# A change to a kernel

A Trainium2 kernel in raw Bass. Each change is traced through the code before it is run; then its result is given, and at the end why.

## The inputs

The reference program's inputs, by name, type and shape:

~~~text
L0_attn_x: float32 [2, 2048, 256]
L0_attn_W_w: float32 [768, 256]
L0_attn_W_b: float32 [768]
L0_attn_proj_w: float32 [256, 256]
L0_attn_proj_b: float32 [256]
L0_attn_ln_g: float32 [256]
L0_attn_ln_b: float32 [256]
L0_attn_rpb: float32 [1023, 16]
L0_ffn_W_Q: float32 [256, 256]
L0_ffn_W_K: float32 [256, 256]
L0_ffn_W_O: float32 [256, 256]
L0_ffn_W_inv: float32 [256, 256]
L0_ffn_V_fwd: float32 [8, 256, 64]
L0_ffn_W_fwd: float32 [8, 256, 64]
L0_ffn_U_fwd: float32 [8, 256, 64]
L0_ffn_b_fwd: float32 [8, 256]
L0_ffn_V_inv: float32 [8, 256, 64]
L0_ffn_W_inv_exp: float32 [8, 256, 64]
L0_ffn_U_inv: float32 [8, 256, 64]
L0_ffn_b_inv: float32 [8, 256]
L0_ffn_router_w1: float32 [256, 256]
L0_ffn_router_b1: float32 [256]
L0_ffn_router_w2: float32 [8, 256]
L0_ffn_router_b2: float32 [8]
L0_ffn_alpha_bi: float32 []
L0_ffn_expert_bias: float32 [8]
L1_attn_log_A: float32 [256, 16]
L1_attn_D_skip: float32 [256]
L1_attn_dt_bias: float32 [256]
L1_attn_W_dt: float32 [256, 256]
L1_attn_b_dt: float32 [256]
L1_attn_W_B: float32 [4096, 256]
L1_attn_b_B: float32 [4096]
L1_attn_W_C: float32 [4096, 256]
L1_attn_b_C: float32 [4096]
L1_ffn_wg1: float32 [256, 64]
L1_ffn_bg1: float32 [64]
L1_ffn_wg2: float32 [64, 40]
L1_ffn_bg2: float32 [40]
L1_ffn_We: float32 [20, 256, 256]
L1_ffn_be: float32 [20, 256]
~~~

## The kernel

This version passes the check below. Parts that the changes do not touch are left out, as marked.

~~~python
from contextlib import ExitStack
import concourse.bass as bass
import concourse.mybir as mybir
ALU = mybir.AluOpType
ACT = mybir.ActivationFunctionType
AX = mybir.AxisListType.X
F32 = mybir.dt.float32
BF16 = mybir.dt.bfloat16
F32R = mybir.dt.float32r
U32 = mybir.dt.uint32
P = 128
B, S, D = 2, 2048, 256
NTOK = B * S
KT = D // P
CH = 512
NCH = NTOK // CH
TPC = CH // P
NT = NTOK // P
TB = S // P
# ... lines 20 to 29 left out
        self.eng, self.sem, self.base, self.n = eng, sem, 0, 0
# ... lines 31 to 45 left out
def after(eng, sem, value):
    if not isinstance(value, int) or value > 0:
        eng.wait_ge(sem, value)
class Space:
# ... lines 50 to 53 left out
    def psum(self, name, shape, dt=F32):
        return self.ctx.enter_context(self.nc.psum_tensor(f"{self.prefix}_{name}", shape, dt))
    def sem(self, name):
        return self.nc.alloc_semaphore(f"{self.prefix}_{name}")
class Region:
    def __init__(self, whole):
        self.whole, self.at = whole[:].rearrange("p k n -> p (k n)"), 0
# ... lines 61 to 68 left out
def phase_qkv(nc, t):
    t.halves = nc.dram_tensor("qk_halves", (2, 2, D, NTOK), F32).ap()
    t.halves5 = t.halves.rearrange("s a (h r) n -> s a h r n", r=HD)
    with nc.cleanup_on_exit(), ExitStack() as ctx:
        sp = Space(nc, ctx, "qkv")
# ... lines 74 to 83 left out
        qk_ps = sp.psum("qk_ps", [P, 4, CH])
        v_ps = sp.psum("v_ps", [P, 4, CH])
# ... lines 86 to 160 left out
        def _(eng):
# ... lines 162 to 167 left out
            step(nc.vector.tensor_scalar(tab[:, 0, 0:RPB], tab[:, 0, 0:RPB], clamped[:, 0:1], float(HD), ALU.subtract, ALU.mult))
            step(nc.vector.tensor_scalar(tab[:, 1, P:P + RPB], tab[:, 1, P:P + RPB], clamped[:, 0:1], float(HD), ALU.subtract, ALU.mult))
# ... lines 170 to 178 left out
                        eng.wait_ge(high_ready, 4 * c + m + 1)
                        if m == 0:
                            eng.wait_ge(stored[s], 64 * i + START)
                        nc.vector.scalar_tensor_tensor(out=low[s][:, m], in0=qk_ps[:, m], scalar=bqk[:, m:m + 1],
                                                       in1=high[s][:, m].bitcast(F32), op0=ALU.add,
                                                       op1=ALU.subtract).then_inc(low_ready, 1)
                        eng.wait_ge(low_ready, 4 * c + m + 1)
                        eng.sem_inc(qk_turns, 1)
                    for j in range(TPC):
                        eng.wait_ge(v_ready, 4 * c + j + 1)
                        nc.vector.tensor_tensor(t.v_sb[:, ds(c * TPC + j, 1), :], v_ps[:, j, 0:D].unsqueeze(1),
                                                bv[:].unsqueeze(1), ALU.add).then_inc(v_turns, 1)
FAR = 8
PAIRS = H
ROWS = 1 + 3 * HD
WIN = 8 * P + P // 2
HALF = TB // 2
RING = 3
GROUPS_OF_KEYS = ((8, 9), (10, 11), (0,), (1,), (2,), (3,), (4, 12), (5, 13), (6, 14), (7, 15))
FAR_LAST = {(0,): (0, 2, 1, 3), (1,): (0, 2, 1, 3), (2,): (0, 2, 1, 3), (3,): (0, 2, 1, 3),
            (4, 12): (0, 2, 1, 3), (5, 13): (0, 2, 1, 3), (6, 14): (0, 2, 1, 3), (7, 15): (0, 2, 1, 3)}
def scored(keys):
    pieces = [(J, c) for J in keys for c in range(J // TPC, S // CH)]
    return [pieces[n] for n in FAR_LAST.get(keys, range(len(pieces)))]
SCORED = [scored(keys) for keys in GROUPS_OF_KEYS]
SEARCHED = [(I, g) for I in reversed(range(TB)) for g in range(I // TPC + 1)]
STEPS, SLOTS = len(SCORED), 4
NP2 = 2 * STEPS * SLOTS
def search_turns():
    turns, at = {}, 0
    for p in range(-1, PAIRS + 1):
        for step in range(STEPS):
            for x in range(SLOTS):
                if p < PAIRS - 1:
                    for b in range(2):
                        turns["max", p + 1, SLOTS * step + x, b] = at
                        at += 1
                if (step, x) == (0, 2) and 0 <= p < PAIRS:
                    turns["row", p, 0] = at
                    at += 1
                if (step, x) == (7, 2) and p < PAIRS - 1:
                    turns["row", p + 1, 1] = at
                    at += 1
                if step == 1 and x in (1, 3) and p > 0:
                    turns["out", p - 1, x // 2] = at
# ... lines 224 to 229 stand in the diff
        stage = [sp.sb(f"stage_{n}", [P, S]) for n in "qk"]
        qs = [sp.sb(f"qs{s}", [P, S], F32R) for s in range(3)]
        ks = [sp.sb(f"ks{s}", [P, S], F32R) for s in range(3)]
        mrow = sp.sb("mrow", [P, S])
        near = [sp.sb(f"near{s}", [P, WIN], BF16) for s in range(2)]
        far = [sp.sb(f"far{s}", [P, 3, WIN], BF16) for s in range(2)]
        prob = Region(t.dt_sb)(2, 2, S)
        vst = [[sp.sb(f"vst{s}{b}", [P, TB, 32]) for b in range(2)] for s in range(2)]
        partmax = sp.sb("partmax", [P, 2, TB, 4])
        mx = [sp.sb(f"mx{n}", [P, 2, HALF]) for n in range(2)]
        mxT = [sp.sb(f"mxT{n}", [2 * HALF, P]) for n in range(2)]
        oT = [sp.sb(f"oT{b}", [P, CH]) for b in range(2)]
        rsum = sp.sb("rsum", [P, 4, 4])
# ... lines 243 to 250 stand in the diff
        near_loaded = [sp.sem(f"near_loaded{s}") for s in range(2)]
        far_loaded = [sp.sem(f"far_loaded{s}") for s in range(2)]
        s1_ready, s1_read = sp.sem("s1_ready"), sp.sem("s1_read")
        s2_ready, s2_read = sp.sem("s2_ready"), sp.sem("s2_read")
        mx_ready = sp.sem("mx_ready")
        mrow_loaded = [sp.sem(f"mrow_loaded{n}") for n in range(2)]
        row_ready = sp.sem("row_ready")
        vst_ready = sp.sem("vst_ready")
        summed = sp.sem("summed")
        oT_ready = sp.sem("oT_ready")
        rsum_ready = sp.sem("rsum_ready")
        pool_set = sp.sem("pool_set")
        block = ctx.enter_context(nc.Block())
        def window(part, h):
            at = t.tables[part, ds(h, 1), 0:1]
            return bass.AP(tensor=at.tensor, offset=at.offset, ap=[[1, P // 2], [1, WIN]])
        def half(b, rows=P // 2):
            return slice(b * P // 2, b * P // 2 + rows)
        def last_search(p, I0):
            x = max(n for n, (I, _) in enumerate(SEARCHED) if I >= I0)
# ... lines 271 to 281 stand in the diff
                    for b in range(2):
                        for r, part in enumerate(parts):
                            lo = b * P // 2 + 1 + r * HD
                            eng.dma_start(stage[n][lo:lo + HD, :], t.halves5[n, part, h, :, b * S:(b + 1) * S]).then_inc(stage_loaded, 16)
            def load_near(h):
                if h >= 2:
                    eng.wait_ge(s1_ready, last_search(h - 2, 0))
                for r in range(2):
                    eng.dma_start(near[h % 2][half(r), :], window(0, h)).then_inc(near_loaded[h % 2], 16)
            def load_far(h):
                after(eng, s2_ready, NP2 * (h - 1))
                for r in range(2):
                    for part in range(3):
                        eng.dma_start(far[h % 2][half(r), part], window(1 + part, h)).then_inc(far_loaded[h % 2], 16)
            def store_max(p, n):
                eng.wait_ge(s1_read, S1_AT["row", p, n] + 1)
                after(eng, row_ready, 4 * p if n == 0 else 4 * p - 2)
                for b in range(2):
                    eng.dma_start(mrow[b * P // 2:b * P // 2 + 1, n * S // 2:(n + 1) * S // 2],
# ... lines 301 to 308 stand in the diff
                store_max(p, 0)
                if p + 2 < PAIRS:
                    load_stack(p + 2)
                if p + 1 < PAIRS:
                    load_far(p + 1)
                if p + 2 < PAIRS:
                    load_near(p + 2)
                if p + 1 < PAIRS:
                    store_max(p + 1, 1)
# ... lines 318 to 327 stand in the diff
                    step(nc.gpsimd.memset(vst[s][b][:, :, HD + 1:32], 0.0))
            def round_stack(p):
                eng.wait_ge(stage_loaded, 192 * (p + 1))
                after(eng, s2_ready, NP2 * (p - 2))
                for n, dst in enumerate((ks, qs)):
                    nc.gpsimd.tensor_copy(dst[p % 3][0:P // 2 + ROWS, :], stage[1 - n][0:P // 2 + ROWS, :]).then_inc(stack_ready, 1)
                    eng.wait_ge(stack_ready, 2 * p + n + 1)
            def gather_values(p):
                after(eng, summed, 2 * STEPS * (p - 1))
                for b in range(2):
                    nc.gpsimd.tensor_copy(vst[p % 2][b][:, :, 0:HD],
                                          t.v_sb[:, b * TB:(b + 1) * TB, p * HD:(p + 1) * HD]).then_inc(vst_ready, 1)
                    eng.wait_ge(vst_ready, 2 * p + b + 1)
            def place_max(p, n):
                eng.wait_ge(mrow_loaded[n], 32 * (p + 1))
                for b in range(2):
                    row, cols = slice(b * P // 2, b * P // 2 + 1), slice(n * S // 2, (n + 1) * S // 2)
                    nc.gpsimd.tensor_copy(qs[p % 3][row, cols], mrow[row, cols]).then_inc(row_ready, 1)
                    eng.wait_ge(row_ready, 4 * p + 3 - 2 * n + b)
            round_stack(0)
            gather_values(0)
            round_stack(1)
            place_max(0, 1)
            for p in range(PAIRS):
                place_max(p, 0)
                if p + 2 < PAIRS:
                    round_stack(p + 2)
                if p + 1 < PAIRS:
                    gather_values(p + 1)
                    place_max(p + 1, 1)
        @block.tensor
# ... lines 359 to 372 stand in the diff
                    if not (has_near or has_mask):
                        mm.then_inc(s1_ready, 1)
                for s in range(2 if has_near else 0):
                    at = 15 * P - I * P + lo + s * P // 2
                    for b in range(2):
                        mm = nc.tensor.matmul(bank[b][:, 0:near_hi - lo], squares_b[half(b), s, 1], near[p % 2][half(b), at:at + near_hi - lo],
                                              start=False, stop=s == 1 and not has_mask)
                        if s == 1 and not has_mask:
                            mm.then_inc(s1_ready, 1)
                for s in range(2 if has_mask else 0):
                    for b in range(2):
                        mm = nc.tensor.matmul(bank[b][:, I * P - lo:hi - lo], squares_b[half(b), s, 0], squares_b[half(b), s, 2],
                                              start=False, stop=s == 1)
                        if s == 1:
                            mm.then_inc(s1_ready, 1)
            def score(p, step, x):
                J, c = SCORED[step][x]
                lo, hi = max(J * P, c * CH), (c + 1) * CH
                far_lo = max(lo, (J + FAR) * P)
                has_far, has_mask = far_lo < hi, lo == J * P
# ... lines 393 to 398 stand in the diff
                    if not (has_far or has_mask):
                        mm.then_inc(s2_ready, 1)
                for n in range(6 if has_far else 0):
                    part, s = n // 2, n % 2
                    at = far_lo - (J + FAR) * P + s * P // 2
                    for b in range(2):
                        mm = nc.tensor.matmul(bank[b][:, far_lo - lo:hi - lo], squares_b[half(b), s, 1],
                                              far[p % 2][half(b), part, at:at + hi - far_lo], start=False, stop=n == 5 and not has_mask)
                        if n == 5 and not has_mask:
                            mm.then_inc(s2_ready, 1)
                for s in range(2 if has_mask else 0):
                    for b in range(2):
                        mm = nc.tensor.matmul(bank[b][:, 0:P], squares_b[half(b), s, 0], squares_b[half(b), s, 3], start=False, stop=s == 1)
                        if s == 1:
                            mm.then_inc(s2_ready, 1)
            def sums(p, step, turn):
                if turn == 0:
                    eng.wait_ge(s2_read, NP2 * p + 2 * SLOTS * (step + 1))
                if step == 0 and turn == 0:
                    eng.wait_ge(vst_ready, 2 * p + 2)
                    after(eng, oT_ready, 2 * p)
                keys = GROUPS_OF_KEYS[step]
                for b in range(2):
                    for x, (J, c) in enumerate(SCORED[step]):
                        if len(keys) == 1:
                            first = b == 0
                        elif keys[1] - keys[0] == 1:
                            first = J == keys[0]
                        else:
                            first = (J == keys[0]) == (b == 0)
                        if first != (turn == 0):
                            continue
                        g = c if b == 0 else 3 - c
                        lo = max(J * P - c * CH, 0)
                        mm = nc.tensor.matmul(o_ps[32 * g:32 * g + 32, b, lo:CH], vst[p % 2][b][:, J, :],
                                              prob[:, b, step % 2, x * CH + lo:(x + 1) * CH],
                                              start=J == (8 if c >= 2 else 0), stop=J == (3, 7, 7, 15 if b == 0 else 7)[c])
                mm.then_inc(summed, 1)
# ... lines 437 to 450 stand in the diff
                    eng.wait_ge(stack_ready, 2 * p + 4)
                    eng.wait_ge(near_loaded[(p + 1) % 2], 32 * ((p + 1) // 2 + 1))
                for step in range(STEPS):
                    if 0 <= p < PAIRS and step in (0, 2):
                        eng.wait_ge(row_ready, 4 * p + 2 + step)
                        eng.wait_ge(far_loaded[p % 2], 96 * (p // 2 + 1))
                    for x in range(SLOTS):
                        if 0 <= p < PAIRS:
                            score(p, step, x)
                        if p + 1 < PAIRS:
                            search(p + 1, SLOTS * step + x)
                        if x in (0, 2) and p >= 0:
                            if step > 0 and p < PAIRS:
                                sums(p, step - 1, x // 2)
                            if step == 0 and p > 0:
                                sums(p - 1, STEPS - 1, x // 2)
                        if (step, x) == (0, 2) and 0 <= p < PAIRS:
                            turn_max(p, 0)
                        if (step, x) == (7, 2) and p + 1 < PAIRS:
                            turn_max(p + 1, 1)
                        if step == 1 and x in (1, 3) and p > 0:
                            turn_out(p - 1, x // 2)
        @block.scalar
        def _(eng):
            def exponential(p, step, x, b):
                J, c = SCORED[step][x]
                lo = max(J * P - c * CH, 0)
                turn = NP2 * p + 2 * (SLOTS * step + x) + b
                if x == 0 and b == 0:
                    after(eng, summed, 2 * (STEPS * p + step - 1))
                eng.wait_ge(s2_ready, turn + 1)
                nc.scalar.activation(prob[:, b, step % 2, x * CH + lo:(x + 1) * CH], s2[:, turn % RING, 0:CH - lo],
                                     ACT.Exp, scale=1.0 / HD).then_inc(s2_read, 1)
            def copy_out(p):
                eng.wait_ge(summed, 2 * STEPS * (p + 1))
                for b in range(2):
                    if p > 0:
                        eng.wait_ge(s1_ready, S1_AT["out", p - 1, b] + 1)
                    nc.scalar.copy(oT[b][:], o_ps[:, b]).then_inc(oT_ready, 1)
            for p in range(PAIRS):
                for step in range(STEPS):
                    for x in range(SLOTS):
                        for b in range(2):
                            exponential(p, step, x, b)
                        if (step, x) == (0, 3) and p > 0:
                            copy_out(p - 1)
# ... lines 497 to 502 stand in the diff
            nc.vector.tensor_copy(squares_b[:], squares[:]).then_inc(const_cast, 1)
            def largest(p, x, b):
                I, g = SEARCHED[x]
# ... lines 506 to 512 stand in the diff
                    eng.wait_ge(s1_ready, S1_AT["row", p - 1, n] + 1)
                nc.vector.tensor_reduce(mx[n][:], partmax[:, :, HALF * n:HALF * n + HALF, :], AX, ALU.max).then_inc(mx_ready, 1)
            def negate(p, n):
# ... lines 516 to 526 stand in the diff
                eng.wait_ge(rsum_ready, 2 * p + b + 1)
                if b == 0:
                    nc.vector.tensor_tensor(out, view[:, :, :, 0:HD], rsum[:].unsqueeze(3).to_broadcast([P, 4, TPC, HD]),
                                            ALU.mult).then_inc(s1_read, 1)
                else:
                    for g in range(4):
                        ins = nc.vector.tensor_tensor(out[:, 3 - g], view[:, g, :, 0:HD],
                                                      rsum[:, g].unsqueeze(2).to_broadcast([P, TPC, HD]), ALU.mult)
                    ins.then_inc(s1_read, 1)
            for p in range(-1, PAIRS + 1):
                for step in range(STEPS):
                    for x in range(SLOTS):
                        if p + 1 < PAIRS:
                            for b in range(2):
                                largest(p + 1, SLOTS * step + x, b)
                            if SLOTS * step + x == SLOTS * 7 - 1:
                                collect(p + 1, 1)
                        if (step, x) == (0, 2) and 0 <= p < PAIRS:
                            negate(p, 0)
                        if (step, x) == (7, 2) and p + 1 < PAIRS:
                            negate(p + 1, 1)
                        if step == 1 and x in (1, 3) and p > 0:
                            normalise(p - 1, x // 2)
                if p + 1 < PAIRS:
                    collect(p + 1, 0)
def place_folded(t):
    in_z, in_dt = Region(t.z_sb), Region(t.dt_sb)
    t.folded = [in_z(KT, D), in_z(KT, D), in_z(KT, D), in_z(2, KT, WF), in_z(2, KT, KR), in_z(KT, D),
                in_z(KT, NSP * NW), in_dt(2, KT, KR), in_dt(KT, D)]
    t.folded_from = [t.wq, t.wk, t.winv, t.vq, t.vk, t.wo, t.bffn, t.u, t.w_dt]
def phase_project(nc, t):
    with nc.cleanup_on_exit(), ExitStack() as ctx:
        sp = Space(nc, ctx, "prj")
        wp = sp.sb("wp", [P, KT, D])
        pb, gain, shift = sp.sb("pb", [P, D]), sp.sb("gain", [P, D]), sp.sb("shift", [P, D])
        ident = sp.sb("ident", [P, P])
        keep = sp.sb("keep", [P, NCH])
        eps = sp.sb("eps", [P, 1])
        ones = sp.sb("ones", [P, CH])
        o = sp.sb("o", [P, TPC, D])
        x = sp.sb("x", [P, TPC, D])
        xp = sp.sb("xp", [P, TPC, D])
        xl = sp.sb("xl", [P, TPC, D])
        oT = sp.sb("oT", [P, 2, KT, P])
        y = sp.sb("y", [P, TPC, D])
# ... lines 572 to 580 left out
        oT_ps = sp.psum("oT_ps", [P, 2, CH])
        y_ps = sp.psum("y_ps", [P, TPC, CH])
        xT_ps = sp.psum("xT_ps", [P, KT, CH])
        const_loaded, pool_set = sp.sem("const_loaded"), sp.sem("pool_set")
# ... lines 585 to 598 left out
        def _(eng):
# ... lines 600 to 602 left out
            for dst, src in ((wp, t.wproj), (pb, t.bproj), (gain, t.ln_g), (shift, t.ln_b), (ident, t.ident), (keep, t.keep)):
                eng.dma_start(dst[:], src).then_inc(const_loaded, 16)
            def load(c):
                after(eng, o_used, c)
                eng.dma_start(o[:], t.o_sb[:, ds(c * TPC, TPC), :]).then_inc(o_loaded, 16)
                after(eng, biased, 2 * c)
# ... lines 609 to 625 left out
            after(eng, folded_loaded, 16 * len(t.folded))
# ... lines 627 to 629 left out
        def _(eng):
            step = Steps(eng, pool_set)
# ... lines 632 to 634 left out
            eng.wait_ge(const_loaded, 96)
# ... lines 636 to 644 left out
        def _(eng):
            eng.wait_ge(const_loaded, 96)
            def project(c):
                eng.wait_ge(o_loaded, 16 * c + 16)
                for j in range(TPC + 1):
                    if j < TPC:
                        after(eng, oT_ready, TPC * c + j - 1)
                        for k in range(KT):
                            mm = nc.tensor.transpose(oT_ps[:, j % 2, k * P:(k + 1) * P], o[:, j, k * P:(k + 1) * P], ident[:])
# ... lines 654 to 657 left out
                    if j > 0:
                        eng.wait_ge(oT_ready, TPC * c + j)
                        after(eng, y_used, TPC * (c - 1) + j + START)
                        for k in range(KT):
                            nc.tensor.matmul(y_ps[:, j - 1, 0:D], oT[:, (j - 1) % 2, k], wp[:, k], start=k == 0, stop=False)
                        if j == 1:
                            eng.wait_ge(biased, 2 * c + 1)
                        mm = nc.tensor.matmul(y_ps[:, j - 1, 0:D], ident[:], xp[:, j - 1], start=False, stop=True)
                        mm.then_inc(y_ready, 1)
            def turn(c):
                eng.wait_ge(x1_ready, c + 1)
                for k in range(KT):
                    eng.wait_ge(xT_ready, KT * c + START)
                    for j in range(TPC):
                        mm = nc.tensor.transpose(xT_ps[:, k, j * P:(j + 1) * P], x1[:, j, k * P:(k + 1) * P], ident[:])
# ... lines 673 to 675 left out
            with eng.Fori(0, NCH - 2) as i:
                turn(i)
                project(i + 2)
            turn(NCH - 2)
            turn(NCH - 1)
        @block.scalar
        def _(eng):
            eng.sem_inc(xT_ready, START)
            eng.wait_ge(pool_set, 3)
            def copy_o(c):
                for j in range(TPC):
                    eng.wait_ge(oT_ps_ready, TPC * c + j + 1)
                    after(eng, y_ready, TPC * c + j - 1 + START)
                    nc.scalar.copy(oT[:, j % 2], oT_ps[:, j % 2, 0:D].rearrange("p (k q) -> p k q", k=KT)).then_inc(oT_ready, 1)
# ... lines 690 to 699 left out
            def write_x1(c):
                eng.wait_ge(shift_ready, c + 1)
                eng.wait_ge(x1_stored, 16 * c + START)
                after(eng, xT_ps_ready, KT * c)
# ... lines 704 to 723 left out
        def _(eng):
# ... lines 725 to 729 left out
            eng.wait_ge(const_loaded, 96)
            eng.wait_ge(pool_set, 3)
# ... lines 732 to 743 left out
            def inner_norm(c):
                eng.wait_ge(std_ready, 2 * c + 1)
                step(nc.vector.reciprocal(rstd[:, 0], std[:, 0]))
                after(eng, x1_ready, c)
                for j in range(TPC):
                    nc.vector.scalar_tensor_tensor(out=y[:, j], in0=y_ps[:, j, 0:D], scalar=mv[:, 0, j, 0:1], in1=gain[:],
                                                   op0=ALU.subtract, op1=ALU.mult).then_inc(y_used, 1)
                eng.wait_ge(y_used, TPC * c + TPC + START)
                eng.wait_ge(biased, 2 * c + 2)
                for j in range(TPC):
                    step.go(nc.vector.scalar_tensor_tensor(out=y[:, j], in0=y[:, j], scalar=rstd[:, 0, j:j + 1], in1=xl[:, j],
                                                           op0=ALU.mult, op1=ALU.add))
# ... lines 756 to 758 left out
            def outer_norm(c):
                eng.wait_ge(std_ready, 2 * c + 2)
                step(nc.vector.reciprocal(rstd[:, 1], std[:, 1]))
                nc.vector.scalar_tensor_tensor(out=less[:], in0=mv[:, 1, :, 0], scalar=-1.0, in1=rstd[:, 1],
                                               op0=ALU.mult, op1=ALU.mult).then_inc(shift_ready, 1)
            def running_sum(c):
                eng.wait_ge(xT_ready, KT * c + KT + START)
                eng.wait_ge(cum_stored, 16 * c + START)
                for k in range(KT):
                    step.go(nc.vector.tensor_tensor_scan(cum[:, k], ones[:], xT[:, k], carry[:, k:k + 1], ALU.mult, ALU.add))
                step.wait()
                nc.vector.tensor_scalar(carry[:].unsqueeze(2), cum[:, :, CH - 1:CH], keep[:, ds(c, 1)], None,
                                        ALU.mult).then_inc(cum_ready, 1)
# ... lines 772 to 791 left out
def phase_combine(nc, t):
    with nc.cleanup_on_exit(), ExitStack() as ctx:
        sp = Space(nc, ctx, "cmb")
# ... lines 795 to 800 left out
        b2, be = sp.sb("b2", [P, KE]), sp.sb("be", [P, KE])
# ... lines 802 to 809 left out
        ps = sp.psum("ps", [P, 4, CH])
# ... lines 811 to 847 left out
        def _(eng):
            for n, (_, rows, left, right, _, _) in enumerate(jobs):
# ... lines 850 to 853 left out
                width = right[0].shape[-1]
                for k in range(KT):
                    mm = nc.tensor.matmul(ps[0:rows, n % 4, 0:width], left[k], right[k], start=k == 0, stop=k == KT - 1)
                mm.then_inc(ready, 1)
        @block.scalar
        def _(eng):
            eng.wait_ge(loaded, 16 * LOADS)
            for n, (dst, rows, _, right, scale, parts) in enumerate(jobs):
                width = right[0].shape[-1]
                eng.wait_ge(ready, n + 1)
                if parts:
# ... lines 865 to 867 left out
                    dst = whole[:, s % 2, 0:width]
                nc.scalar.activation(dst, ps[0:rows, n % 4, 0:width], ACT.Identity, scale=scale).then_inc(evac, 1)
        @block.vector
        def _(eng):
# ... lines 872 to 889 left out
            step(nc.vector.tensor_scalar(bosum[:], bopart[:, 0], pick[:, 0:1], None, ALU.mult))
            step(nc.vector.scalar_tensor_tensor(out=bosum[:], in0=bopart[:, 1], scalar=pick[:, 1:2], in1=bosum[:],
                                                op0=ALU.mult, op1=ALU.add))
            step(nc.vector.scalar_tensor_tensor(out=t.bo_stack[:], in0=bopart[:, 2], scalar=pick[:, 2:3], in1=bosum[:],
                                                op0=ALU.mult, op1=ALU.add))
def phase_fused(nc, t):
    with nc.cleanup_on_exit(), ExitStack() as ctx:
        sp = Space(nc, ctx, "ffn")
        ident, idb = sp.sb("ident", [P, P]), sp.sb("idb", [P, P], BF16)
# ... lines 899 to 925 left out
        work = sp.psum("work", [P, 4, CH])
        o_ps = sp.psum("o_ps", [P, 2, CH])
        lg_ps = sp.psum("lg_ps", [P, CH])
        xT_ps = sp.psum("xT_ps", [P, CH])
        const_loaded, pool_set = sp.sem("const_loaded"), sp.sem("pool_set")
# ... lines 931 to 949 left out
        for g in range(NG):
# ... lines 951 to 953 left out
            ORDER += [("weight", n) for n in WEIGHED.get(g, ())]
# ... lines 955 to 981 left out
        def _(eng):
            eng.sem_inc(xT_stored, START)
            eng.dma_start(ident[:], t.ident).then_inc(const_loaded, 16)
            def load(c):
                after(eng, lo_ready, 2 * c)
                eng.dma_start(raw[:, 0], t.x1T[:, :, ds(c * CH, CH)]).then_inc(raw_loaded, 16)
                eng.dma_start(raw[:, 1], t.cumT[:, :, ds(c * CH, CH)]).then_inc(raw_loaded, 16)
            def load_res(c):
                after(eng, o_read, TPC * c)
# ... lines 991 to 1006 left out
        def _(eng):
            nc.gpsimd.memset(eps[:], EPS).then_inc(pool_set, 1)
            nc.gpsimd.memset(one[:], 1.0).then_inc(pool_set, 1)
        @block.tensor
        def _(eng):
            eng.sem_inc(xT_ps_ready, START)
            eng.wait_ge(const_loaded, 16)
# ... lines 1014 to 1024 left out
            def logits(c):
                emptied(eng, c, ("hidden", 3))
                after(eng, wT_ready, c)
# ... lines 1028 to 1034 left out
            def turn_x2(c, k):
# ... lines 1036 to 1038 left out
                for j in range(TPC):
                    mm = nc.tensor.transpose(xT_ps[:, j * P:(j + 1) * P], y[:, j, k * P:(k + 1) * P], ident[:])
                mm.then_inc(xT_ps_ready, 1)
            def step_size(c, m, bank):
                eng.wait_ge(x_lo_ready, KT * (c + 1))
                col = slice(m * P, (m + 1) * P)
                for k in range(KT):
                    mm = exact(work[:, bank], t.wdt_hi[:, k, col], t.wdt_lo[:, k, col], x_hi[:, k], x_lo[:, k], k == 0, k == KT - 1)
# ... lines 1047 to 1053 left out
            def outputs(c):
                for j in range(TPC):
                    after(eng, o_read, TPC * c + j - 1)
# ... lines 1057 to 1100 left out
        def _(eng):
            eng.sem_inc(xT_ready, START)
            eng.wait_ge(pool_set, 2)
# ... lines 1104 to 1109 left out
            def hidden(c):
                for n in range(4):
                    br, m = n // 2, n % 2
                    filled(eng, c, ("hidden", n))
                    if n == 0:
                        after(eng, lg_ready, c)
                    nc.scalar.activation(hT[:, br, m], work[:, n % 4], ACT.Gelu, bias=t.routerb[:, m:m + 1]).then_inc(act_read, 1)
            def sums(c, g):
                filled(eng, c, ("w", g))
                after(eng, ky_used, NG * c + g - 1)
                nc.scalar.copy(ky[:, g % 2], work[:, AT[("w", g)] % 4]).then_inc(act_read, 1)
            def turned(c):
                eng.wait_ge(wT_ps_ready, c + 1)
                after(eng, o_ready, TPC * c)
# ... lines 1124 to 1133 left out
            def add_bias(c, m, bank):
                nc.scalar.activation(pre[:, m], work[:, bank], ACT.Identity, bias=t.dt_bias_sb[:, m:m + 1]).then_inc(act_read, 1)
# ... lines 1136 to 1178 left out
        def _(eng):
            step = Steps(eng, dve_step)
            eng.wait_ge(pool_set, 2)
            eng.wait_ge(const_loaded, 16)
            nc.vector.tensor_copy(idb[:], ident[:]).then_inc(idb_ready, 1)
# ... lines 1184 to 1187 left out
            def multiply(c, g):
                emptied(eng, c, ("w", g))
                if g == 0:
                    after(eng, o_ready, TPC * c)
                nc.vector.tensor_tensor(prod[:, g], work[:, AT[("v", g)] % 4], ky[:, g % 2], ALU.mult).then_inc(dve_read, 1)
# ... lines 1193 to 1196 left out
            def shift(c):
# ... lines 1198 to 1200 left out
                step(nc.vector.tensor_reduce(red[:], lg[:], AX, ALU.max))
                nc.vector.tensor_tensor(lg[:], lg[:], flat(red[:]), ALU.subtract).then_inc(shifted, 1)
            def weights(c):
                eng.wait_ge(exp_ready, c + 1)
                step(nc.vector.tensor_reduce(red[:], lg[:], AX, ALU.add))
                step(nc.vector.tensor_tensor(den[:], red[:].rearrange("p (n b) -> p n b", b=2),
                                             t.count_sb[:, ds(c * TPC, TPC)].unsqueeze(2).to_broadcast([P, TPC, 2]), ALU.mult))
                step(nc.vector.reciprocal(inv[:], den[:].rearrange("p n b -> p (n b)")))
                step(nc.vector.tensor_tensor(wts[:].rearrange("p n (b k) -> p (n b) k", b=2), lg[:], flat(inv[:]), ALU.mult))
                after(eng, wT_ps_ready, c)
# ... lines 1211 to 1214 left out
            def weigh(c, g):
                filled(eng, c, ("weight", g))
                nc.vector.tensor_tensor(prod[:, g], work[:, AT[("weight", g)] % 4], prod[:, g], ALU.mult).then_inc(dve_read, 1)
            def norm(c):
# ... lines 1219 to 1232 left out
                for j in range(TPC):
                    ins = nc.vector.tensor_scalar(y[:, j], y[:, j], mv[:, j, 0:1], rstd[:, j:j + 1], ALU.subtract, ALU.mult)
# ... lines 1235 to 1239 left out
            def minus_abs(c):
                nc.vector.scalar_tensor_tensor(out=expn[:], in0=pre[:], scalar=-1.0, in1=pre[:],
                                               op0=ALU.mult, op1=ALU.min).then_inc(abs_ready, 1)
# ... lines 1243 to 1291 left out
def phase_scan(nc, t):
    with nc.cleanup_on_exit(), ExitStack() as ctx:
        sp = Space(nc, ctx, "ssm")
# ... lines 1295 to 1307 left out
        a_ps = sp.psum("a_ps", [P, A_RING, CH])
        b_ps = sp.psum("b_ps", [P, B_RING, CH])
        c_ps = sp.psum("c_ps", [P, C_RING, CH])
# ... lines 1311 to 1414 left out
        def _(eng):
            eng.sem_inc(multiplied, H_RING)
            def multiply(n, i):
# ... lines 1418 to 1421 left out
                nc.gpsimd.tensor_tensor(at, at, h[:, i % H_RING], ALU.mult).then_inc(multiplied, 1)
# ... lines 1423 to 1441 left out
        def _(eng):
# ... lines 1443 to 1450 left out
            def driven(n, i):
                m, unit = i // NCH, UNITS * n + i
                eng.wait_ge(b_ready, unit + 1)
                nc.vector.scalar_tensor_tensor(out=inp[:, i % 2], in0=b_ps[:, i % B_RING], scalar=cur[:, m, 3:4],
                                               in1=u[:, m, chunk(i % NCH)], op0=ALU.add, op1=ALU.mult).then_inc(b_read, 1)
            def decayed(n, i):
# ... lines 1457 to 1459 left out
                nc.vector.scalar_tensor_tensor(out=inp[:, i % 2], in0=a_ps[:, i % A_RING], scalar=1.0, in1=inp[:, i % 2],
                                               op0=ALU.subtract, op1=ALU.mult).then_inc(inp_ready, 1)
            def scan(n, i):
# ... lines 1463 to 1465 left out
                nc.vector.tensor_tensor_scan(h[:, i % H_RING], a_ps[:, i % A_RING], inp[:, i % 2],
                                             0.0 if first else h[:, (i - 1) % H_RING, CH - 1:CH],
                                             ALU.mult, ALU.add).then_inc(h_ready, 1)
# ... lines 1469 to 1489 left out
            nc.vector.tensor_scalar(par[:, 1], par[:, 1], -1.0, None, ALU.mult).then_inc(negated, 1)
# ... lines 1491 to 1493 left out
            nc.vector.tensor_tensor(par[:, 4], par[:, 4], par[:, 2], ALU.mult).then_inc(par_ready, 1)
# ... lines 1495 to 1508 left out
def phase_mixture(nc, t):
    with nc.cleanup_on_exit(), ExitStack() as ctx:
        sp = Space(nc, ctx, "moe")
        WS = 5
        ident, idb = sp.sb("ident", [P, P]), sp.sb("idb", [P, P], BF16)
# ... lines 1514 to 1522 left out
        be = sp.sb("be", [EB, D])
# ... lines 1524 to 1547 left out
        ex = sp.psum("ex", [P, 4, CH])
        z_ps = sp.psum("z_ps", [P, CH])
        xT_ps = sp.psum("xT_ps", [P, CH])
        rt_ps = sp.psum("rt_ps", [P, CH])
        be_ps = sp.psum("be_ps", [P, CH])
        const_loaded, pool_set = sp.sem("const_loaded"), sp.sem("pool_set")
# ... lines 1554 to 1573 left out
        HALF = NW2 // 2
        PAIRS = NCH // 2
        SLOTS = [(j, n) for j in range(TPC) for n in range(NW2)]
        @block.sync
        def _(eng):
            eng.sem_inc(out_stored, START)
            loads = ((ident, t.ident), (g1, t.g1), (b1, t.g1b), (g2, t.g2), (b2, t.g2b), (iota, t.iota),
                     (be, t.bmoe), (pick, t.pick20))
            def load(c):
                after(eng, z_ps_ready, 2 * c)
                eng.dma_start(z[:], t.z_sb[:, :, ds(c * CH, CH)]).then_inc(z_loaded, 16)
            load(0)
            for dst, src in loads:
                eng.dma_start(dst[:], src).then_inc(const_loaded, 16)
# ... lines 1588 to 1602 left out
        def _(eng):
            nc.gpsimd.memset(eps[:], EPS).then_inc(pool_set, 1)
# ... lines 1605 to 1611 left out
            with eng.Fori(0, NT // 2) as i:
                for s in range(2):
                    tile = 2 * i + s
                    for m in range(HALF):
                        if m < HALF - 1:
                            eng.wait_ge(odd_read, tile * HALF + m + 2 + 2)
                            if m > 0:
                                eng.wait_ge(odd_added, tile * HALF + m + 3)
                            nc.gpsimd.tensor_tensor(odd[:, s], odd[:, s], term[:, m % 2], ALU.add).then_inc(odd_added, 1)
                        else:
                            eng.wait_ge(odd_added, tile * HALF + m + 3)
                            nc.gpsimd.tensor_tensor(odd[:, s, 0], odd[:, s, 0], odd[:, s, 1], ALU.add).then_inc(odd_added, 1)
        @block.tensor
        def _(eng):
            eng.wait_ge(const_loaded, 16 * 8)
            eng.wait_ge(idb_ready, 1)
            def turn_z(c, half):
                if half == 0:
                    eng.wait_ge(z_loaded, 16 * c + 16)
                after(eng, z_read, 2 * c + half)
                for j in range(2):
                    for k in range(KT):
                        tok = slice((2 * half + j) * P, (2 * half + j + 1) * P)
                        mm = nc.tensor.transpose(z_ps[:, (j * KT + k) * P:(j * KT + k + 1) * P], z[:, k, tok], ident[:])
                mm.then_inc(z_ps_ready, 1)
            def turn_x(c, s, k):
                if k == 0:
                    eng.wait_ge(x3_ready, c + 1)
                after(eng, x_lo_ready, KT * c + k)
                for j in range(TPC):
                    mm = nc.tensor.transpose(xT_ps[:, j * P:(j + 1) * P], x3[s][:, j, k * P:(k + 1) * P], ident[:])
                mm.then_inc(xT_ps_ready, 1)
            def hidden(c, s):
                eng.wait_ge(g1_ready, 1)
                eng.wait_ge(x_lo_ready, KT * (c + 1))
                after(eng, gT_ready, c)
# ... lines 1648 to 1663 left out
            def experts(c, s, j, n):
                tok = slice(j * P, (j + 1) * P)
                if n == 0:
# ... lines 1667 to 1669 left out
                    after(eng, be_read, TPC * c + j)
# ... lines 1671 to 1673 left out
                eng.wait_ge(odd_read if n % 2 else even_read, (TPC * c + j) * HALF + n // 2 + 1)
                bank = (j * NW2 + n) % 4
                cols = slice(n * CH, (n + 1) * CH)
                for k in range(KT):
                    nc.tensor.matmul(ex[:, bank], x_hi[s][:, k, tok], we_hi[:, k, cols], start=k == 0, stop=False)
                    nc.tensor.matmul(ex[:, bank], x_hi[s][:, k, tok], we_lo[:, k, cols], start=False, stop=False)
                    mm = nc.tensor.matmul(ex[:, bank], x_lo[s][:, k, tok], we_hi[:, k, cols], start=False, stop=k == KT - 1)
                mm.then_inc(ex_ready, 1)
            for half in range(2):
                turn_z(0, half)
# ... lines 1684 to 1709 left out
        def _(eng):
# ... lines 1711 to 1729 left out
            def scale(c, s, j, n):
# ... lines 1731 to 1735 left out
                else:
                    eng.wait_ge(odd_added, tile * HALF + m + (1 if m < 2 else 2))
# ... lines 1738 to 1743 left out
            eng.wait_ge(pool_set, 1)
# ... lines 1745 to 1781 left out
        def _(eng):
# ... lines 1783 to 1785 left out
            def read_z(c, s, half):
                eng.wait_ge(z_ps_ready, 2 * c + half + 1)
                for j in range(2):
                    ins = nc.vector.bn_stats(stats[:, 0, 2 * half + j], z_ps[:, j * D:(j + 1) * D])
                step(ins)
                nc.vector.tensor_copy(x3[s][:, 2 * half:2 * half + 2], z_ps[:].rearrange("p (j d) -> p j d", j=2)).then_inc(z_read, 1)
# ... lines 1792 to 1800 left out
            def normalise(c, s, j):
                for n in range(j, j + 2):
                    ins = nc.vector.tensor_scalar(x3[s][:, n], x3[s][:, n], mv[:, 0, n, 0:1], rstd[:, 0, n:n + 1], ALU.subtract, ALU.mult)
# ... lines 1804 to 1810 left out
            def shift(c):
# ... lines 1812 to 1814 left out
                step(nc.vector.tensor_reduce(red[:], pr[:], AX, ALU.max))
# ... lines 1816 to 1819 left out
            def largest(c):
                eng.wait_ge(exp_ready, c + 1)
                step(nc.vector.tensor_reduce(red[:], pr[:], AX, ALU.add))
                step(nc.vector.reciprocal(inv[:], red[:]))
                nc.vector.tensor_tensor(pr[:], pr[:], over(inv[:]), ALU.mult)
# ... lines 1825 to 1831 left out
            def gates(c, s):
# ... lines 1833 to 1835 left out
                step.go(nc.vector.tensor_tensor(gate[s][:], gate[s][:], over(top[:, :, 0]), ALU.mult))
                step(nc.vector.tensor_tensor(gtmp[:], gtmp[:], over(top[:, :, 1]), ALU.mult))
# ... lines 1838 to 1844 left out
            def even(c, s, j, n):
# ... lines 1846 to 1852 left out
                if n > 0:
                    eng.wait_ge(even_read, tile * HALF + n // 2 + 2)
                for a in range(2):
                    ins = nc.vector.scalar_tensor_tensor(out=total, in0=ex[:, (j * NW2 + n) % 4, a * D:(a + 1) * D],
                                                         scalar=gate[s][:, j, 2 * n + a:2 * n + a + 1],
                                                         in1=total, op0=ALU.mult, op1=ALU.add)
# ... lines 1859 to 1861 left out
            def finish(c, s, j):
                tile = TPC * c + j
                total = acc[:, s, j]
                eng.wait_ge(even_read, (tile + 1) * HALF + 2)
                eng.wait_ge(odd_added, (tile + 1) * HALF + 3)
# ... lines 1867 to 1869 left out
            def write_out(c, s, j):
                if j == 0:
                    eng.wait_ge(out_stored, 16 * c + START)
                ins = nc.vector.tensor_scalar(out[:, j], acc[:, s, j], mv[:, 1, j, 0:1], rstd[:, 1, j:j + 1], ALU.subtract, ALU.mult)
# ... lines 1874 to 1881 left out
            eng.wait_ge(const_loaded, 16 * 8)
            nc.vector.tensor_copy(idb[:], ident[:]).then_inc(idb_ready, 1)
            step(nc.vector.tensor_copy(g1_hi[:], g1[:]))
            nc.vector.tensor_tensor(g1_lo[:], g1[:], g1_hi[:].bitcast(F32), ALU.subtract).then_inc(g1_ready, 1)
            for half in range(2):
                read_z(0, 0, half)
# ... lines 1888 to 1900 left out
            step(nc.vector.tensor_scalar(be[:], bepart[:, 0], pick[:, 0:1], None, ALU.mult))
            step(nc.vector.scalar_tensor_tensor(out=be[:], in0=bepart[:, 1], scalar=pick[:, 1:2], in1=be[:], op0=ALU.mult, op1=ALU.add))
            nc.vector.scalar_tensor_tensor(out=be_stack[:], in0=bepart[:, 2], scalar=pick[:, 2:3], in1=be[:],
                                           op0=ALU.mult, op1=ALU.add).then_inc(be_ready, 1)
# ... lines 1905 to 1944 left out
            with eng.Fori(0, PAIRS - 2) as i:
                step.enter(i, 2 * (TPC * HALF + 2 + 1 + 1 + 3 + 2 + 3 + 6 + 3 + TPC))
# ... lines 1947 to 1954 left out
def host_layout(v):
    import numpy as np
    v = {k: np.asarray(a) for k, a in v.items()}
# ... lines 1958 to 1974 left out
    a["ident"] = eye
    hidden = np.where(np.arange(P)[None, :] > np.arange(P)[:, None], f(-1e30), f(0))
    a["squares"] = np.stack([eye, eye[::-1], hidden, hidden.T], axis=1)
# ... lines 1978 to 1994 left out
    def picked(width):
        return np.repeat(np.eye(3, dtype=f)[list(right)], width, axis=0)
# ... lines 1997 to 2022 left out
    return {k: np.ascontiguousarray(w) for k, w in a.items()}
def open_fused(nc, ctx, t):
    sp = Space(nc, ctx, "fus")
# ... lines 2026 to 2037 left out
def declare(nc, arrays):
# ... lines 2039 to 2049 left out
    t.ident = array("ident")
    t.squares = array("squares")
# ... lines 2052 to 2070 left out
    t.be = array("be")
# ... lines 2072 to 2090 left out
def program(nc, t):
    t.qk = nc.dram_tensor("qk_parts", (2, 3, D, NTOK), BF16).ap()
# ... lines 2093 to 2113 left out
def kernel(**inputs):
# ... lines 2115 to 2122 left out
    r = run_bass_kernel_spmd(nc, [{f"in_{k}": a for k, a in arrays.items()}], core_ids=[0])
    return np.asarray(r.results[0]["out"]).reshape(B, S, D)
~~~

## The check

Each version is built for the chip and then run in the instruction-level simulator with its race detector on. The run must end, and the outputs must be finite and agree with the reference within bounds. A version can fail by a data race, a semaphore race, a deadlock, NaN or inf, wrong values, a read of memory that it has not written, or a refusal by the build. The simulator fills memory that was never written with NaN and refuses most reads of bytes that still belong to an earlier tile.

## Change 1, to the kernel above

~~~diff
--- before.py
+++ after.py
@@ -224,6 +224,15 @@
                     at += 1
     return turns
 S1_AT = search_turns()
+def search_banks():
+    banks, free, used = {}, {}, {}
+    for turn, at in S1_AT.items():
+        alone = turn[0] == "max" and turn[1] == 0 or turn[:3] == ("row", 0, 1)
+        bank = at % (2 * RING) if alone else at % RING
+        banks[at], free[at] = bank, used.get(bank, -1) + 1
+        used[bank] = at
+    return banks, free, 1 + max(at for bank, at in used.items() if bank >= RING)
+S1_BANK, S1_FREE, ALONE = search_banks()
 def phase_attention(nc, t):
     with nc.cleanup_on_exit(), ExitStack() as ctx:
         sp = Space(nc, ctx, "att")
@@ -243,8 +252,8 @@
         ident = sp.sb("ident", [P, P])
         squares = sp.sb("squares", [P, 2, 4, P])
         squares_b = sp.sb("squares_b", [P, 2, 4, P], BF16)
-        s1 = sp.psum("s1", [P, RING, CH])
-        s2 = sp.psum("s2", [P, RING, CH])
+        s12 = sp.psum("s12", [P, 2 * RING, CH])
+        s1, s2 = s12, s12[:, RING:2 * RING]
         o_ps = sp.psum("o_ps", [P, 2, CH])
         const_loaded, const_cast = sp.sem("const_loaded"), sp.sem("const_cast")
         stage_loaded, stack_ready = sp.sem("stage_loaded"), sp.sem("stack_ready")
@@ -271,11 +280,7 @@
             return S1_AT["max", p, x, 1] + 1
         @block.sync
         def _(eng):
-            for r in range(2):
-                for s in range(2):
-                    eng.dma_start(squares[half(r), s], t.squares[half(s)]).then_inc(const_loaded, 16)
-            eng.dma_start(ident[:], t.ident).then_inc(const_loaded, 16)
-            eng.wait_ge(pool_set, 4)
+            eng.wait_ge(pool_set, 2)
             def load_stack(h):
                 after(eng, stack_ready, 2 * h)
                 for n, parts in enumerate(((0, 0, 1), (0, 1, 0))):
@@ -301,8 +306,12 @@
                                   mxT[n][b * HALF:(b + 1) * HALF, :]).then_inc(mrow_loaded[n], 16)
             load_stack(0)
             load_near(0)
+            for r in range(2):
+                for s in range(2):
+                    eng.dma_start(squares[half(r), s], t.squares[half(s)]).then_inc(const_loaded, 16)
+            eng.dma_start(ident[:], t.ident).then_inc(const_loaded, 16)
+            load_stack(1)
             load_far(0)
-            load_stack(1)
             load_near(1)
             store_max(0, 1)
             for p in range(PAIRS):
@@ -318,10 +327,7 @@
         @block.gpsimd
         def _(eng):
             step = Steps(eng, pool_set)
-            for n in range(2):
-                step(nc.gpsimd.memset(stage[n][:], 0.0))
-            for b in range(2):
-                step(nc.gpsimd.memset(stage[1][b * P // 2:b * P // 2 + 1, :], 1.0))
+            step(nc.gpsimd.memset(stage[0][:], 0.0))
             for s in range(2):
                 for b in range(2):
                     step(nc.gpsimd.memset(vst[s][b][:, :, HD:HD + 1], 1.0))
@@ -359,14 +365,14 @@
         def _(eng):
             eng.wait_ge(const_loaded, 80)
             eng.wait_ge(const_cast, 2)
-            eng.wait_ge(pool_set, 12)
+            eng.wait_ge(pool_set, 10)
             def search(p, x):
                 I, g = SEARCHED[x]
                 lo, hi = g * CH, min(g * CH + CH, (I + 1) * P)
                 near_hi = min(hi, (I - FAR + 1) * P)
                 has_near, has_mask = near_hi > lo, hi == (I + 1) * P
-                bank = [s1[:, S1_AT["max", p, x, b] % RING] for b in range(2)]
-                after(eng, s1_read, S1_AT["max", p, x, 1] - RING + 1)
+                bank = [s1[:, S1_BANK[S1_AT["max", p, x, b]]] for b in range(2)]
+                after(eng, s1_read, max(S1_FREE[S1_AT["max", p, x, b]] for b in range(2)))
                 for b in range(2):
                     mm = nc.tensor.matmul(bank[b][:, 0:hi - lo], qs[p % 3][half(b, ROWS), I * P:(I + 1) * P],
                                           ks[p % 3][half(b, ROWS), lo:hi], start=True, stop=not (has_near or has_mask))
@@ -393,6 +399,8 @@
                 turn = NP2 * p + 2 * (SLOTS * step + x)
                 bank = [s2[:, (turn + b) % RING] for b in range(2)]
                 after(eng, s2_read, turn + 1 - RING + 1)
+                if turn == 0:
+                    eng.wait_ge(s1_read, ALONE)
                 for b in range(2):
                     mm = nc.tensor.matmul(bank[b][:, 0:hi - lo], ks[p % 3][half(b, ROWS), J * P:(J + 1) * P],
                                           qs[p % 3][half(b, ROWS), lo:hi], start=True, stop=not (has_far or has_mask))
@@ -437,14 +445,14 @@
             def turn_max(p, n):
                 at = S1_AT["row", p, n]
                 eng.wait_ge(mx_ready, 2 * p + 2 - n)
-                eng.wait_ge(s1_read, at - RING + 1)
-                nc.tensor.transpose(s1[0:2 * HALF, at % RING, 0:P], mx[n][:].rearrange("p b i -> p (b i)"), ident[:]).then_inc(s1_ready, 1)
+                eng.wait_ge(s1_read, S1_FREE[at])
+                nc.tensor.transpose(s1[0:2 * HALF, S1_BANK[at], 0:P], mx[n][:].rearrange("p b i -> p (b i)"), ident[:]).then_inc(s1_ready, 1)
             def turn_out(p, b):
                 at = S1_AT["out", p, b]
                 eng.wait_ge(oT_ready, 2 * p + b + 1)
-                eng.wait_ge(s1_read, at - RING + 1)
+                eng.wait_ge(s1_read, S1_FREE[at])
                 for n in range(TPC):
-                    mm = nc.tensor.transpose(s1[:, at % RING, n * P:(n + 1) * P], oT[b][:, n * P:(n + 1) * P], ident[:])
+                    mm = nc.tensor.transpose(s1[:, S1_BANK[at], n * P:(n + 1) * P], oT[b][:, n * P:(n + 1) * P], ident[:])
                 mm.then_inc(s1_ready, 1)
             for p in range(-1, PAIRS + 1):
                 if p + 1 < PAIRS:
@@ -497,6 +505,7 @@
             copy_out(PAIRS - 1)
         @block.vector
         def _(eng):
+            nc.vector.memset(stage[1][:], 1.0).then_inc(pool_set, 1)
             nc.vector.memset(partmax[:], -3.0e38).then_inc(const_cast, 1)
             eng.wait_ge(const_loaded, 80)
             eng.wait_ge(const_cast, 1)
@@ -506,7 +515,7 @@
                 at = S1_AT["max", p, x, b]
                 width = min(CH, (I + 1) * P - g * CH)
                 eng.wait_ge(s1_ready, at + 1)
-                nc.vector.tensor_reduce(partmax[:, b, I, g:g + 1], s1[:, at % RING, 0:width], AX, ALU.max).then_inc(s1_read, 1)
+                nc.vector.tensor_reduce(partmax[:, b, I, g:g + 1], s1[:, S1_BANK[at], 0:width], AX, ALU.max).then_inc(s1_read, 1)
             def collect(p, n):
                 eng.wait_ge(s1_read, last_search(p, HALF * n))
                 if p > 0:
@@ -516,11 +525,11 @@
                 at = S1_AT["row", p, n]
                 eng.wait_ge(s1_ready, at + 1)
                 after(eng, mrow_loaded[n], 32 * p)
-                nc.vector.tensor_scalar(mxT[n][:], s1[0:2 * HALF, at % RING, 0:P], -1.0, None, ALU.mult).then_inc(s1_read, 1)
+                nc.vector.tensor_scalar(mxT[n][:], s1[0:2 * HALF, S1_BANK[at], 0:P], -1.0, None, ALU.mult).then_inc(s1_read, 1)
             def normalise(p, b):
                 at = S1_AT["out", p, b]
                 eng.wait_ge(s1_ready, at + 1)
-                view = s1[:, at % RING].rearrange("p (n g d) -> p g n d", n=TPC, g=4)
+                view = s1[:, S1_BANK[at]].rearrange("p (n g d) -> p g n d", n=TPC, g=4)
                 out = t.o_sb[:, b * TB:(b + 1) * TB, p * HD:(p + 1) * HD].rearrange("p (c n) d -> p c n d", c=4)
                 eng.wait_ge(s1_read, at)
                 nc.vector.reciprocal(rsum[:], view[:, :, :, HD]).then_inc(rsum_ready, 1)
~~~

### Trace

1. Hunks in order.
   - `search_banks` adds `S1_BANK`, `S1_FREE` and `ALONE`.
   - PSUM `s1` and `s2` become one `s12` of 6 banks, with `s2` a view of banks 3 to 5.
   - Sync drops its opening const loads and waits `pool_set` for 2 instead of 4. The const loads move after `load_near(0)`, and `load_stack(1)` moves before `load_far(0)`.
   - Gpsimd keeps one stage memset (`stage[0]`) and the vst memsets.
   - Tensor waits `pool_set` for 10 instead of 12. `search`, `turn_max` and `turn_out` use the tables, and `score` waits `s1_read` for `ALONE` at turn 0.
   - Vector gains `nc.vector.memset(stage[1][:], 1.0).then_inc(pool_set, 1)`. Its reads of `s1` use `S1_BANK`.

2. Bank table. SEARCHED has 4·(1+2+3+4) = 40 entries, which equals STEPS·SLOTS = 10·4. In the trip p=-1 the "max" turns of pair 0 take 80 places, and ("row",0,1) takes one after slot 30, at 2·31 = 62. Places 0 to 80 are therefore `alone` and use at % 6. Places 0 to 5 have banks 0 to 5 and free 0. Place 6 has bank 0 and free 1. Place 62 has bank 2, last used at 56, so free 57. The last places in banks 3, 4 and 5 are 75, 76 and 77, so ALONE = 78.

3. Does the change of ring size at place 81 leave a bank unprotected? 81 % 3 = 0, and bank 0 was last used at 78, so free is 79. Place 82 has bank 1, last used at 79, free 80. Place 83 has bank 2, last used at 80, free 81. Each wait covers the reader of the previous user of that bank. `search` takes the max over both b, so both banks are covered. Vector reads in place order and increments `s1_read` once per read, so the counts match the places.

4. Can s2 meet s1 in banks 3 to 5? `score(0,0,0)` has turn 0 and executes `eng.wait_ge(s1_read, ALONE)`, which is 78 and so includes the reader of place 77. Later scores follow in Tensor's program order. After place 80, S1_BANK is at % 3, never 3 or more. Vector reaches 81 reads in its trip p=-1 without needing any score, so no cycle arises here. Space: 6 + 2 banks = 8, as before. `s12[:, RING:2 * RING]` is an access pattern that takes the same later slices.

5. Sync order. `load_stack(1)` waits `stack_ready` for 2. That needs `round_stack(0)`, which needs `stage_loaded` 192 = 12 DMAs · 16, all from `load_stack(0)`. `load_far(0)` waits for nothing, so its later place blocks only Tensor's `far_loaded` wait in trip 0. The const loads precede the `stack_ready` wait, so Vector's wait for `const_loaded` 80 = 5·16 is met. No cycle.

6. Contents of stage. The removed lines put 0 in both stages and then 1.0 in both 64-partition halves of `stage[1]`, which is all 128 partitions. The new Vector memset writes 1.0 to all of `stage[1]`, and Gpsimd writes 0 to `stage[0]`. The values are the same, if the memsets precede the DMAs.

7. Who increments `pool_set` now? Gpsimd does `step = Steps(eng, pool_set)` and then one stage memset. The vst loops give 2·2·2 = 8 more: `memset(vst[s][b][:, :, HD:HD + 1], 1.0)` and `memset(vst[s][b][:, :, HD + 1:32], 0.0)`. That is 9 from Gpsimd and 1 from Vector, total 10. Tensor's wait for 10 needs all of them, so that one is unambiguous.

8. Is sync's `eng.wait_ge(pool_set, 2)` equally definite? It is meant to say `stage[0]` by Gpsimd plus `stage[1]` by Vector. Gpsimd alone also yields 2: the `stage[0]` memset brings 1, and the first vst memset (16 elements per partition) brings 2. Nothing in the printed Gpsimd code makes its second step wait for Vector. The old code had a single producer in order, so 4 meant the four stage memsets. Here two different sets of increments satisfy 2.

9. Real timing. Vector's memset covers 2048 fp32 elements at one cycle each (the Trainium skill's Vector page gives a memset one cycle per element), about 2.1 µs at 0.96 GHz. Gpsimd covers the same width at 1.2 GHz, roughly 1.8 µs on the port-bound rate, then a very short memset. The two are close enough that the Gpsimd-only path to 2 is plausible. Sync would then start `stage[1]` loads from `load_stack(0)` while Vector is still writing 1.0 there.

10. Do Gpsimd's own step waits also suffer? The body of `Steps` is mostly left out. Its fields are `self.eng, self.sem, self.base, self.n`, and elsewhere `step.go` plus a separate `step.wait()` stands beside the plain `step(...)`, which points to an increment followed by a wait for the running count. On that reading, the first step waits for `pool_set` >= 1, and Vector's increment, ordered with nothing on Gpsimd, can meet it before the `stage[0]` memset ends. The same holds for counts 2 to 9. The ambiguity of step 8 does not rest on this reading.

11. Does any other wait order Vector's memset before sync's DMA? Sync waits on nothing else before `load_stack(0)`, since `after(eng, stack_ready, 0)` is void. `const_cast` is awaited only by Vector and Tensor. So `pool_set` 2 is the only guard, and it is ambiguous.

12. Remaining: the memset added on Vector sits before the partmax memset and touches other bytes. Vector's waits on `const_cast` 1 and Tensor's on 2 keep their counts. `collect`, `negate` and `normalise` keep their semaphores.

13. Weighing. The PSUM ring change holds on every trip traced. The fault is the shared `pool_set`: increments from Gpsimd and Vector are mutually unordered, while intermediate values are waited on by sync and most likely by Gpsimd's steps. The consequence would be a data race on `stage[1]`, but the ambiguous wait comes earlier. The forecast is a semaphore race, with a data race next in likelihood.

Verdict before the run: it fails with a semaphore race (chance of passing: 7 in 100).

### Result

The version failed with a semaphore race.

~~~text
SemaphoreRace: Pool (I-994) waits for semaphore $120 att_pool_set >= 1, which can be met by Pool (I-992) (incremented it to 1) and also by DVE (I-14958) (incremented it to 2): on hardware the wait may pass after either.
~~~

## Trying a fix

Step 10 found this fault: Pool's wait I-994 for `att_pool_set` >= 1 can be met by Pool's I-992 or by the DVE memset I-14958. Steps 8 and 11 give sync's matching wait. The repair must give Vector its own semaphore and reduce both `pool_set` counts by one.

~~~diff
--- before.py
+++ after.py
@@ -270,4 +270,5 @@
         rsum_ready = sp.sem("rsum_ready")
         pool_set = sp.sem("pool_set")
+        stage_set = sp.sem("stage_set")
         block = ctx.enter_context(nc.Block())
         def window(part, h):
@@ -281,5 +282,6 @@
         @block.sync
         def _(eng):
-            eng.wait_ge(pool_set, 2)
+            eng.wait_ge(pool_set, 1)
+            eng.wait_ge(stage_set, 1)
             def load_stack(h):
                 after(eng, stack_ready, 2 * h)
@@ -366,5 +368,5 @@
             eng.wait_ge(const_loaded, 80)
             eng.wait_ge(const_cast, 2)
-            eng.wait_ge(pool_set, 10)
+            eng.wait_ge(pool_set, 9)
             def search(p, x):
                 I, g = SEARCHED[x]
@@ -506,5 +508,5 @@
         @block.vector
         def _(eng):
-            nc.vector.memset(stage[1][:], 1.0).then_inc(pool_set, 1)
+            nc.vector.memset(stage[1][:], 1.0).then_inc(stage_set, 1)
             nc.vector.memset(partmax[:], -3.0e38).then_inc(const_cast, 1)
             eng.wait_ge(const_loaded, 80)
~~~

Pool alone now raises `pool_set`, to 1 + 8 = 9, which Tensor awaits. Sync waits for `stage[0]` by `pool_set` 1 and for `stage[1]` by `stage_set` 1, so both memsets precede the DMAs, and later readers follow through `stage_loaded`. One more semaphore is needed. The remaining risk is a fault hidden in the new bank table or in the moved loads; the recounted waits show none. Chance of passing: 90 in 100.

The patched version passed the check.

The run confirms that the patch cures the fault; that both races are gone on a chip rests on the code, since the patched version was not run on one. Each wait on `pool_set` or `stage_set` now has one producing engine, and Vector's memset stays free of Pool's. "The repair must give Vector its own semaphore" is too strong: one already incremented by Vector alone, `const_cast`, could carry the increment with its waits recounted. Nothing of the change is given up.

## Why change 1 failed

The deciding rule lies behind the message: an increment that a wait does not count, but that could meet it in place of a counted one, must be ordered after the wait, or after the increments that the wait counts. Vector's increment of `pool_set` is ordered after neither for Pool's wait for 1. Before the change only Gpsimd incremented `pool_set`, which protected `step` and sync's `wait_ge(pool_set, 4)`.

The reported wait is nearly harmless, since the next Pool memset writes `vst`. Sync's wait is not: on a chip 1.0 can overwrite loaded rows of `stage[1]`, depending on timing (not run).

The trace in hindsight. Step 8 decided it, with sync's wait; step 10 named the Gpsimd wait of the message. That step rested on the left-out body of `Steps`, and the result settles that its first step waits for 1. Step 3 is false in "increments `s1_read` once per read": `normalise` reads the bank twice for b = 0 and five times for b = 1, with one increment; the rate is once per place, so its conclusion holds. Step 6 is false in "both 64-partition halves of `stage[1]`, which is all 128 partitions" and in "The values are the same": the removed slice `b * P // 2:b * P // 2 + 1` is one row, so the old code put 1.0 only in rows 0 and 64 and left 0 elsewhere. The new memset leaves 1.0 also in the rows of each half from `ROWS` on, which the loads do not fill. That does no harm, since the matmuls of `search` and `score` on `qs` and `ks` read only `half(b, ROWS)`. Recounted and right: place 62, free 57, ALONE 78, 81 places, 12 loads, total 10. The race on `stage[1]` in steps 9 and 11 was not reached by the failing run; the patched version lacks it, since sync waits for `stage_set`. Tensor's 9 does not cover that memset and need not: sync's loads into `stage[1]` come after it.

To carry over. When part of an initialisation moves to another engine but keeps incrementing the same semaphore, check every intermediate wait on it, the first engine's own step waits included. A wait for the full total is unambiguous; a wait for less is safe only where each increment that it does not count, but that could meet it in place of a counted one, is ordered after the wait or after the increments that it counts.
